# A change to a kernel

A Trainium2 kernel in raw Bass. Each change is traced through the code before it is run; then its result is given, and at the end why.

## The inputs

From the reference program:

~~~python
kernel_name = 'mk_flamingo_gated_d4_seqx_r4_87e1f9'
~~~

The reference program's inputs, by name, type and shape:

~~~text
x: float32 [2, 1024, 256]
ctx_1024: float32 [2, 77, 256]
mask_1x1xSxS2_ik0: int32 [1, 1, 1024, 77]
g_xattn: float32 [4]
g_ffn: float32 [4]
L0_xattn_Wq: float32 [256, 256]
L0_xattn_bq: float32 [256]
L0_xattn_Wk: float32 [256, 256]
L0_xattn_bk: float32 [256]
L0_xattn_Wv: float32 [256, 256]
L0_xattn_bv: float32 [256]
L0_xattn_Wo: float32 [256, 256]
L0_xattn_bo: float32 [256]
L0_ffn_gate_w: float32 [16, 256]
L0_ffn_Wg: float32 [16, 512, 256]
L0_ffn_Wu: float32 [16, 512, 256]
L0_ffn_Wd: float32 [16, 256, 512]
L0_ffn_Ws_g: float32 [512, 256]
L0_ffn_Ws_u: float32 [512, 256]
L0_ffn_Ws_d: float32 [256, 512]
L1_xattn_Wq: float32 [64, 256]
L1_xattn_bq: float32 [64]
L1_xattn_Wk: float32 [64, 256]
L1_xattn_bk: float32 [64]
L1_xattn_Wv: float32 [256, 256]
L1_xattn_bv: float32 [256]
L1_ffn_w1: float32 [1024, 256]
L1_ffn_conv_w: float32 [1024, 1, 3]
L1_ffn_conv_b: float32 [1024]
L1_ffn_w2: float32 [256, 1024]
L2_xattn_W: float32 [256, 256]
L2_xattn_b: float32 [256]
L2_ffn_w_up: float32 [1024, 256]
L2_ffn_w_down: float32 [256, 1024]
L3_xattn_w_q: float32 [256, 256]
L3_xattn_w_k: float32 [256, 256]
L3_xattn_w_v: float32 [256, 256]
L3_xattn_w_o: float32 [256, 256]
L3_ffn_wg: float32 [8, 256]
L3_ffn_w1: float32 [8, 512, 256]
L3_ffn_w3: float32 [8, 512, 256]
L3_ffn_w2: float32 [8, 256, 512]
~~~

## The kernel

This version passes the check below. Parts that the changes do not touch are left out, as marked.

~~~python
from contextlib import ExitStack
import numpy as np
import concourse.bass as bass
from concourse import mybir
F32 = mybir.dt.float32
F32R = mybir.dt.float32r
BF16 = mybir.dt.bfloat16
F16 = mybir.dt.float16
I32 = mybir.dt.int32
U32 = mybir.dt.uint32
ALU = mybir.AluOpType
ACT = mybir.ActivationFunctionType
AX = mybir.AxisListType
P = 128
B, S, D = 2, 1024, 256
NT = B * S // P
TB = S // P
KT = D // P
L = 77
H, HD = 16, 16
# ... lines 21 to 35 left out
def sbuf(nc, ctx, name, shape, dt=F32):
    _used[name] = _used.get(name, 0) + 1
    name = f"{name}_{_used[name]}"
    return ctx.enter_context(nc.sbuf_tensor(name, shape, dt))
def semaphores(nc, ctx, prefix, names):
    made = [ctx.enter_context(nc.semaphore(prefix + n)) for n in names.split()]
    _made.extend(made)
    return made
def lasting_semaphores(nc, ctx, prefix, names):
    return [ctx.enter_context(nc.semaphore(prefix + n)) for n in names.split()]
def reused_semaphores(nc, ctx, prefix, names, old):
    made = []
    for n in names.split():
        was = old.pop(0)
        _made.remove(was)
        made.append(ctx.enter_context(nc.semaphore(prefix + n, num=was.num)))
    return made
def runs_of(sems):
    runs = []
    for n in sorted(sem.num for sem in sems):
        if runs and runs[-1][1] == n:
            runs[-1][1] = n + 1
        else:
# ... lines 59 to 65 stand in the diff
                pool.sem_clear(range(first, end))
    _made.clear()
def constants(nc, ctx, K):
    K.ps = ctx.enter_context(nc.psum_tensor("ps", [P, 8, 512], F32))
    K.x = sbuf(nc, ctx, "x_sb", [P, NT, D])
    K.xn = sbuf(nc, ctx, "xn_sb", [P, NT, D])
    K.ident = sbuf(nc, ctx, "ident", [P, P])
    K.identb = sbuf(nc, ctx, "identb", [P, P], BF16)
    K.zeros = sbuf(nc, ctx, "zeros", [P, D])
    K.ones = sbuf(nc, ctx, "ones", [P, P])
    K.head8 = sbuf(nc, ctx, "head8", [P, 8])
# ... lines 77 to 82 stand in the diff
    K.ctx_nat = sbuf(nc, ctx, "ctx_nat", [L, B, D])
    K.ctxT = sbuf(nc, ctx, "ctxT", [P, KT, B * L])
    K.st = sbuf(nc, ctx, "bn_st", [P, NT, 6])
    K.nv = sbuf(nc, ctx, "norm_vec", [P, 10, NT])
    K.x_in = semaphores(nc, ctx, "x_in", "0 1 2 3")
class Opening:
# ... lines 89 to 96 stand in the diff
                     self.ins["x"][b, h * 512:(h + 1) * 512].rearrange("(t p) d -> p t d", p=P)).then_inc(self.K.x_in[q], 16)
    def sync(self, sp):
        K, ins = self.K, self.ins
        sp.dma_start(K.ctx_nat[:, :, :], ins["ctx_1024"].rearrange("b k d -> k b d")).then_inc(self.ctx_in, 16)
        sp.dma_start(K.gate[:, :, :], ins["gates"].partition_broadcast(P)).then_inc(self.gate_in, 16)
# ... lines 102 to 106 left out
        dst, src, sem = self.mask_load
        sp.dma_start(dst, src).then_inc(sem, 16)
        for dst, src in self.rest[0]:
# ... lines 110 to 112 left out
    def gpsimd(self, pool):
        K, const = self.K, self.const
# ... lines 115 to 126 left out
        for c in range(CHUNKS):
            own = K.own[:, 3 * c:3 * c + 3]
            pool.affine_select(out=own, in_=own, compare_op=ALU.is_ge, fill=0.0,
                               base=c * P - min(c * P // L, H - 3) * L,
                               pattern=[[-L, 3]], channel_multiplier=1).then_inc(const, 1)
        pool.wait_ge(const, 9 + CHUNKS)
        pool.affine_select(out=K.head8[:, :], in_=K.head8[:, :], compare_op=ALU.is_ge, fill=0.0,
                           base=HD - 1, pattern=[[HD, 8]], channel_multiplier=-1).then_inc(const, 1)
        for c in range(CHUNKS):
            own = K.own[:, 3 * c:3 * c + 3]
# ... lines 137 to 142 stand in the diff
        pe.wait_ge(self.const, 8)
        pe.wait_ge(self.ctx_in, 16)
# ... lines 145 to 154 left out
        K = self.K
# ... lines 156 to 164 left out
class Weights:
    def __init__(self, nc, ctx, ins):
        self.nc, self.ctx, self.ins, self.loads = nc, ctx, ins, []
# ... lines 168 to 171 left out
    def rows(self, name):
        src = self.ins[name].rearrange("(k p) o -> p k o", p=P)
        return self.add(name, list(src.shape), src)
    def experts(self, name):
        src = self.ins[name].rearrange("e (k p) o -> p e k o", p=P)
# ... lines 177 to 184 left out
class Rows:
    def __init__(self, nc, ctx, K, tag, groups, made=None):
        self.K, self.groups = K, groups
        self.s_vec, self.s_pow, self.s_shift, self.by_dve, self.by_act = made or semaphores(
            nc, ctx, tag, "vec pow shift by_dve by_act")
    def moments(self, dve, g):
        nv, st = self.K.nv, self.K.st
        lo, hi = self.groups[g]
# ... lines 193 to 206 left out
        lo, hi = self.groups[g]
        pool.wait_ge(self.s_vec, 7 * g + 7)
        pool.tensor_tensor(nv[:, 7, lo:hi], nv[:, 6, lo:hi], self.K.npow[:, lo:hi], ALU.pow).then_inc(self.s_pow, 1)
    def shift(self, dve, g):
        nv = self.K.nv
        lo, hi = self.groups[g]
        dve.wait_ge(self.s_pow, g + 1)
        dve.scalar_tensor_tensor(nv[:, 8, lo:hi], nv[:, 3, lo:hi], -1.0, nv[:, 7, lo:hi], ALU.mult,
                                 ALU.mult).then_inc(self.s_shift, 1)
    def on_pool(self, pool, lo, hi, done):
        K, nv = self.K, self.K.nv
# ... lines 218 to 220 left out
    def on_dve(self, dve, lo, hi):
        K, nv = self.K, self.K.nv
        with dve.Fori(lo, hi) as t:
            dve.tensor_scalar(K.xn[:, t, :], K.x[:, t, :], nv[:, 3, bass.ds(t, 1)], nv[:, 7, bass.ds(t, 1)],
                              ALU.subtract, ALU.mult).then_inc(self.by_dve, 1)
    def on_act(self, act, lo, hi):
        K, nv = self.K, self.K.nv
# ... lines 228 to 232 left out
        self.norm = Rows(nc, ctx, K, "early_rows_", [(0, TB), (TB, NT)])
        self.stat, self.rows = semaphores(nc, ctx, "early_rows_", "stat rows")
# ... lines 235 to 241 left out
def multihead(nc, ctx, K, tag, layer, wq, wk, wv, wo, k_in, v_in, q_in, rest_in, bq=None, bk=None, bvc=None, bo=None,
              mask=None, opening=None, early=None, prefetch=(), ahead=None):
    NC = -(-H * L // P)
    HV = HD + 1
    head0 = [min(c * P // L, H - 3) for c in range(NC)]
    rows = [min(P, H * L - c * P) for c in range(NC)]
    G4 = 4 * L
    RG = 32
    G2 = 2 * L
# ... lines 251 to 256 stand in the diff
    ahead_rows = 4 if first else 0
    with ExitStack() as c:
        kT = sbuf(nc, c, tag + "kT", [P, KT, B * L])
        kblk = sbuf(nc, c, tag + "kblk", [P, B, KT, G2])
        vblk = sbuf(nc, c, tag + "vblk", [P, B, NC, 3, HV])
        vnat = sbuf(nc, c, tag + "vnat", [L, B, D])
        qT = sbuf(nc, c, tag + "qT", [P, KT, S])
# ... lines 264 to 270 left out
        if bo is not None:
            gbo = sbuf(nc, c, tag + "gbo", [P, D])
            bvb = sbuf(nc, c, tag + "bvb", [P, KT, P])
# ... lines 274 to 304 stand in the diff
                    ahead.sync(sp, x_done)
            @block.tensor
# ... lines 307 to 313 stand in the diff
                        elif u < 2:
                            pe.wait_ge(norm.by_dve, t + 1)
# ... lines 316 to 324 stand in the diff
                    pe.wait_ge(s_used, n + 3)
                    for t in (2 * u, 2 * u + 1):
                        for k in range(KT):
# ... lines 328 to 334 stand in the diff
                            m = pe.matmul(ps[:, banks[ct], :], wq[:, k, ct * P:(ct + 1) * P],
                                          K.xnT[:, k, lo:lo + 512], start=(k == 0), stop=(k == KT - 1))
                        m.then_inc(q_ps, 1)
                def values_of_context():
# ... lines 339 to 342 left out
                    m.then_inc(s_vc, 1)
                def scores(n):
# ... lines 345 to 351 stand in the diff
                            m = pe.matmul(ps[:, g, ct * G2:(ct + 1) * G2], qT[r, ct, i * P:(i + 1) * P], kblk[r, b, ct, :],
                                          start=(ct == 0), stop=(ct == KT - 1 and mask is None), skip_group_check=True)
                    if mask is not None:
# ... lines 355 to 383 left out
                def turn_heads(n):
                    pe.wait_ge(on_ready, n + 1)
                    if n:
                        pe.wait_ge(x_done, n)
                    for k in range(KT):
                        m = pe.transpose(ps[:, 7, k * P:(k + 1) * P], on[:, n % 2, k * P:(k + 1) * P], K.ident[:, :])
# ... lines 390 to 395 stand in the diff
                    m.then_inc(y_ready, 1)
                def keys_of_context():
                    for ct in range(KT):
                        for k in range(KT):
                            m = pe.matmul(ps[:, 4, ct * 256:ct * 256 + B * L], wk[:, k, ct * P:(ct + 1) * P],
                                          K.ctxT[:, k, :], start=(k == 0), stop=(k == KT - 1))
                    m.then_inc(s_kv, 1)
                if first:
                    opening.tensor(pe)
                    pe.wait_ge(*k_in)
                    keys_of_context()
                    pe.wait_ge(*v_in)
                    values_of_context()
# ... lines 409 to 442 stand in the diff
                    if n - 1 in SECOND:
                        pe.wait_ge(s_turned, SECOND[n - 1] + 1)
                    if n == TB - 2:
                        pe.wait_ge(s_used, n + 2)
                        queries(1, 0, (0, 1))
# ... lines 448 to 463 stand in the diff
                        pe.wait_ge(q_sb, 8)
                        scores(n + 2)
# ... lines 466 to 474 left out
                if ahead is not None:
                    ahead.tensor_end(pe)
            @block.scalar
            def _(act):
# ... lines 479 to 485 stand in the diff
                    act.activation(K.xnT[:, :, 2 * u * P:(2 * u + 2) * P].rearrange("p k (t c) -> p k t c", t=2),
# ... lines 487 to 493 stand in the diff
                        else:
                            act.activation(dst, ps[:, banks[ct], :], ACT.Identity, bias=bq[:, ct:ct + 1]).then_inc(q_sb, 1)
                def exps(n):
                    act.wait_ge(p_in, n + 1)
                    if n >= 2:
                        act.wait_ge(pt_ps, 3 * (n - 1))
                    act.activation(pr[:, n % 2, :], sm[:, n % 2, :], ACT.Exp).then_inc(p_ready, 1)
                def copy_values():
                    act.wait_ge(s_vc, 1)
                    act.activation(vnat[:, :, :].rearrange("p b d -> p (b d)"), ps[0:L, 5, :], ACT.Copy).then_inc(s_vn, 1)
                def copy_keys():
                    act.wait_ge(s_kv, 1)
                    for ct in range(KT):
                        if bk is None:
                            act.activation(kT[:, ct, :], ps[:, 4, ct * 256:ct * 256 + B * L], ACT.Copy).then_inc(s_kt, 1)
# ... lines 509 to 514 stand in the diff
                    copy_keys()
                    copy_values()
# ... lines 517 to 538 stand in the diff
                    if n == TB - 2:
                        copy_queries(1, 0, (0, 1))
                        copy_queries(1, 1, (2, 3))
                    for r, (lo, hi) in enumerate(rounds):
                        if n and r == 2:
                            act.wait_ge(oT_ps, n)
# ... lines 545 to 568 left out
                act.wait_ge(oT_ps, NT)
                act.activation(oT[:, :], ps[:, 7, 0:D], ACT.Copy).then_inc(oT_sb, 1)
                if ahead is not None:
                    ahead.scalar_end(act)
            @block.gpsimd
# ... lines 574 to 580 stand in the diff
                for g in range(len(norm.groups)):
                    if first or g:
                        norm.root(pool, g)
                if ahead is not None:
                    ahead.gpsimd(pool)
            @block.vector
            def _(dve):
                def keys(b):
                    for ct in range(KT):
                        dve.tensor_tensor(kblk[:, b, ct, :].rearrange("p (h k) -> p h k", h=2),
                                          kT[:, ct, b * L:(b + 1) * L].unsqueeze(1).broadcast_to([P, 2, L]),
                                          K.headpair[:, :].unsqueeze(2).broadcast_to([P, 2, L]), ALU.mult).then_inc(s_kblk, 1)
                def front(n):
# ... lines 594 to 617 left out
                def residual(n):
# ... lines 619 to 625 left out
                    if ahead is not None:
                        stats.then_inc(ahead.stat, 1)
                def statistics(g, lo, hi):
                    dve.wait_ge(K.x_in[g], 16)
                    for t in range(lo, hi):
                        dve.bn_stats(K.st[:, t, :], K.x[:, t, :]).then_inc(s_stat, 1)
# ... lines 632 to 680 stand in the diff
                            dve.wait_ge(norm.by_act, 4)
                        elif n == TB:
# ... lines 683 to 695 left out
        self.K, self.wT, self.wn, self.bc, self.loaded = K, wT, wn, bc, loaded
        self.a, self.cr, self.eo, self.bcb = a, cr, eo, bcb
        self.s_e, self.s_eb, self.s_bc, self.s_a, self.s_ab, self.stat, self.by_pool, self.s_tr, self.s_copied = sems
        self.norm = Rows(None, None, K, "", self.GROUPS, row_sems)
# ... lines 700 to 703 left out
        K, ps = self.K, self.K.ps
# ... lines 705 to 721 left out
        ps = self.K.ps
# ... lines 723 to 735 left out
        K, nv = self.K, self.K.nv
# ... lines 737 to 744 left out
        K = self.K
# ... lines 746 to 753 left out
        K = self.K
# ... lines 755 to 758 left out
    def scores(self, pe, g, bank):
        b = 4 * g // TB
        for i in range(4):
            t = 4 * g + i
            for k in range(KT):
                m = pe.matmul(self.K.ps[:, bank, i * L:(i + 1) * L], self.K.xnT[:, k, t * P:(t + 1) * P],
                              self.a[:, k, b * L:(b + 1) * L], start=(k == 0), stop=(k == KT - 1))
        return m
# ... lines 767 to 773 left out
        self.K, self.tu, self.wv, self.part = K, tu, wv, part
# ... lines 775 to 782 left out
        for dst, src in self.loads:
# ... lines 784 to 806 left out
def align_and_ternary(nc, ctx, K, tag, side, tw, layer, prefetch, after):
    F, FT, W = tw.F, tw.FT, 512
    NG = B * S // W
    ps = K.ps
    with ExitStack() as c:
# ... lines 812 to 839 left out
        def rounded_by_act(n):
# ... lines 841 to 847 stand in the diff
                for dst, src, sem in prefetch:
                    sp.dma_start(dst, src).then_inc(sem, 16)
            @block.tensor
            def _(pe):
# ... lines 852 to 869 left out
                def scores(g):
                    pe.wait_ge(a_turned, 2 * g)
                    if g == 3:
                        pe.wait_ge(a_tb, 2)
                    side.scores(pe, g, SCORES[g]).then_inc(a_ps, 1)
# ... lines 875 to 1390 left out
        self.K, self.E, self.gw, self.gw_in, self.xn_dram = K, E, gw, gw_in, xn_dram
        self.norm = Rows(nc, ctx, K, tag + "n_", self.GROUPS)
        self.lgT = sbuf(nc, ctx, tag + "lgT", [96, 512])
        self.n_out = 4 * 16
        self.stat, self.tr, self.turned, self.lg_ps, self.lg_sb, self.l_ps, self.rows_out = semaphores(
            nc, ctx, tag, "stat tr turned lg_ps lg_sb l_ps rows_out")
    def sync(self, sp, x_done):
        K = self.K
# ... lines 1399 to 1409 left out
        for g, (lo, hi) in enumerate(self.GROUPS[:4]):
# ... lines 1411 to 1420 left out
        lo, hi = self.GROUPS[4]
# ... lines 1422 to 1442 left out
        K, ps = self.K, self.K.ps
# ... lines 1444 to 1472 left out
        K = self.K
# ... lines 1474 to 1480 left out
        K = self.K
        def copy_rows(u):
            act.wait_ge(self.tr, u + 1)
            act.activation(K.xnT[:, :, 2 * u * P:(2 * u + 2) * P],
                           K.ps[:, u - 4, :].rearrange("p (k c) -> p k c", k=KT), ACT.Copy).then_inc(self.turned, 1)
# ... lines 1486 to 1494 left out
        self.NTILE = (2 * B * S + E * (P - 1)) // P
        NTILE = self.NTILE
# ... lines 1497 to 1543 left out
        self.K, self.wqn, self.wk, self.wv, self.bq, self.bk, self.bv, self.loaded = K, wqn, wk, wv, bq, bk, bv, loaded
        self.norm = Rows(nc, ctx, K, tag + "n_", self.GROUPS)
# ... lines 1546 to 1552 left out
        self.gate = K.gate[:, 0, layer:layer + 1]
    def keys_tensor(self, pe):
        K, ps, QK = self.K, self.K.ps, self.QK
# ... lines 1556 to 1572 left out
        ps, QK = self.K.ps, self.QK
# ... lines 1574 to 1582 left out
    def turn_rows(self, pe, u, *free):
        K = self.K
        pe.wait_ge(self.norm.by_act, 2 * u + 2)
        for sem, n in free:
            pe.wait_ge(sem, n)
        for t in (2 * u, 2 * u + 1):
            for k in range(KT):
                m = pe.transpose(K.ps[:, 6 + u % 2, (2 * k + t % 2) * P:(2 * k + t % 2 + 1) * P],
                                 K.xn[:, t, k * P:(k + 1) * P], K.ident[:, :])
        m.then_inc(self.tr, 1)
    def copy_rows(self, act, u):
        K = self.K
        act.wait_ge(self.tr, u + 1)
        act.activation(K.xnT[:, :, 2 * u * P:(2 * u + 2) * P],
                       K.ps[:, 6 + u % 2, :].rearrange("p (k c) -> p k c", k=KT), ACT.Copy).then_inc(self.turned, 1)
    def scores(self, pe, g, *free):
        K, b = self.K, g * 512 // S
        pe.wait_ge(self.turned, 2 * g + 2)
        for sem, n in free:
            pe.wait_ge(sem, n)
        for k in range(KT):
            m = pe.matmul(K.ps[0:L, g % 2, :], self.a[:, k, b * L:(b + 1) * L], K.xnT[:, k, g * 512:(g + 1) * 512],
                          start=(k == 0), stop=(k == KT - 1))
        m.then_inc(self.s_ps, 1)
# ... lines 1607 to 1623 left out
        K = self.K
# ... lines 1625 to 1637 left out
        self.K, self.wneg, self.xd, self.act_s = K, wneg, xd, act_s
        self.side, self.tw, self.free = side, tw, free
        F, FT = self.F, self.FT
        self.norm = Rows(nc, ctx, K, tag + "n_", self.GROUPS)
# ... lines 1642 to 1659 left out
        self.qT = sbuf(nc, ctx, tag + "qT", [P, 2, F], BF16)
# ... lines 1661 to 1665 left out
        self.part = sbuf(nc, ctx, tag + "part", [P, 2, 32])
# ... lines 1667 to 1671 left out
        self.gate = K.gate[:, 1, layer:layer + 1]
# ... lines 1673 to 1675 left out
    def hidden(self, b, f):
        if b == 1 and f < 4:
            return self.K.xnT[:, f // 2, (f % 2) * S:(f % 2 + 1) * S]
        if b == 1:
            return self.late[:, f - 4, :]
        return self.act_s[:, f, :]
    def sync(self, sp):
        for dst, src in self.loads:
# ... lines 1684 to 1719 left out
    def moments(self, dve, g):
        dve.wait_ge(self.stat, self.GROUPS[g][1])
        self.norm.moments(dve, g)
# ... lines 1723 to 1726 left out
        lo, hi = self.GROUPS[g]
# ... lines 1728 to 1746 left out
    def turn_rows(self, pe, u, *free):
        for sem, n in free:
            pe.wait_ge(sem, n)
        pe.wait_ge(self.s_deq, 2 * u + 2)
        for t in (2 * u, 2 * u + 1):
            for k in range(KT):
                m = pe.transpose(self.K.ps[:, self.bank(u), (2 * k + t % 2) * P:(2 * k + t % 2 + 1) * P],
                                 self.xd[:, t, k * P:(k + 1) * P], self.K.ident[:, :])
        m.then_inc(self.x_ps, 1)
# ... lines 1756 to 1762 left out
        hi = self.xh[u // 4][:, :, cols]
# ... lines 1764 to 1817 left out
    def down(self, pe, b, i, *free):
        n = b * TB + i
        pe.wait_ge(self.u_sb, n + 1)
        for sem, count in free:
            pe.wait_ge(sem, count)
        for f in range(self.FT):
            m = pe.matmul(self.K.ps[:, 6 + i % 2, 0:D], self.qT[:, i % 2, f * P:(f + 1) * P], self.q2[:, f, :],
                          start=(f == 0), stop=(f == self.FT - 1))
        m.then_inc(self.y_ps, 1)
# ... lines 1827 to 1853 left out
        K, n = self.K, b * TB + i
# ... lines 1855 to 1885 left out
def expert_choice_ffn(nc, ctx, K, tag, ahead, buf, layer, acc_dram, nxt, make_bit, make_side, next_weights, old, cleared):
# ... lines 1887 to 1891 left out
    ps = K.ps
# ... lines 1893 to 1895 left out
    with ExitStack() as c:
# ... lines 1897 to 1922 left out
        out_dma = semaphores(nc, c, tag, "out_dma0 out_dma1")
        acc_in = semaphores(nc, c, tag, "acc_in0 acc_in1 acc_in2 acc_in3")
        w_in, d_in = buf.w_in, buf.d_in
# ... lines 1926 to 1932 stand in the diff
                             K.x[:, 2 * FIRST:NT, :]).then_inc(x_kept, 16)
# ... lines 1934 to 1943 left out
                with sp.Fori(1, E // 2) as pair:
                    e = 2 * pair
                    for p in range(2):
# ... lines 1947 to 1950 left out
                        dst, src, sem = buf.down_load(e + p, p)
# ... lines 1952 to 2036 left out
            def down(pe, n, p, w):
                pe.wait_ge(h_sb, n + 3)
                pe.wait_ge(y_sb, n + 1)
                for j in range(2):
                    for f in range(FT):
                        m = pe.matmul(ps[:, 4 + p, j * D:(j + 1) * D], hT[p][:, f, j * P:(j + 1) * P], w[:, f, :],
                                      start=(f == 0), stop=(f == FT - 1))
                m.then_inc(y_ps, 1)
# ... lines 2045 to 2405 left out
                def hidden(n, p):
                    dve.wait_ge(ge_sb, n + 2)
                    dve.wait_ge(u_ps, n + 1)
                    dve.wait_ge(y_ps, n + 1)
                    dve.tensor_tensor(hT[p][:, :, :].rearrange("p a c -> p (a c)"), ge[p][:, :],
                                      ps[:, 2:4, :].rearrange("p a c -> p (a c)"), ALU.mult).then_inc(h_sb, 1)
# ... lines 2412 to 2457 left out
                def moments(q):
                    dve.wait_ge(acc_in[q], 16)
                    for t in range(4 * q, 4 * q + 4):
                        dve.bn_stats(K.st[:, t, :], K.x[:, t, :]).then_inc(nxt.stat, 1)
                    dve.wait_ge(nxt.stat, 4 * q + 4)
                    nxt.norm.moments(dve, q)
# ... lines 2464 to 2577 left out
def top2_ffn(nc, ctx, K, tag, ahead, layer, w1, w3, w2, n_up, w2_loads):
    E, F, TOP = 8, 512, 2
    FT = F // P
    ps = K.ps
    NTILE = ahead.NTILE
    xn_dram, out_rows = ahead.xn_dram, ahead.out_rows
    gate = K.gate[:, 1, layer:layer + 1]
    with ExitStack() as r:
# ... lines 2586 to 2590 left out
        both = sbuf(nc, r, tag + "both", [P, NT, E], BF16)
# ... lines 2592 to 2595 left out
        hi = sbuf(nc, r, tag + "hi", [P, TOP, NT])
        lo = sbuf(nc, r, tag + "lo", [P, TOP, NT], F16)
        gwt = sbuf(nc, r, tag + "gwt", [P, 3, TOP, NT])
        part = sbuf(nc, r, tag + "part", [P, 3, TOP, NT], BF16)
# ... lines 2600 to 2613 left out
        (step, far, ratio, oh_rdy, rank_ps, cells, slot_ps, take_rdy, give_rdy, w_rdy, w_ps, te_rdy, xt_ps, xt_sb, h1_ps,
         up_ps, silu, h_sb, w_sb, y_ps, y_sb, w2_in, yo_free) = semaphores(
            nc, r, tag, "step far ratio oh_rdy rank_ps cells slot_ps take_rdy give_rdy w_rdy w_ps te_rdy xt_ps xt_sb "
            "h1_ps up_ps silu h_sb w_sb y_ps y_sb w2_in yo_free")
        x_in, y_out = K.rows_taken, K.rows_given
# ... lines 2619 to 2625 stand in the diff
                    sp.dma_start(dst, src).then_inc(w2_in, 16)
                sp.wait_ge(ahead.rows_out, ahead.n_out)
                sp.wait_ge(w2_in, 16 * len(w2_loads))
            @block.gpsimd
# ... lines 2630 to 2655 left out
            def _(pe):
# ... lines 2657 to 2684 left out
                def expert_of(j):
                    where = te[0:1, j:j + 1] if isinstance(j, int) else te[0:1, bass.ds(j, 1)]
                    return pe.value_load(where, min_val=0, max_val=E - 1)
# ... lines 2688 to 2694 left out
                def down(j, p, e):
                    pe.wait_ge(h_sb, j + 3)
                    pe.wait_ge(y_sb, j + 2)
                    for f in range(FT):
                        m = pe.matmul(ps[:, Y_BANK, 0:D], hid[p][:, f * P:(f + 1) * P], w2[:, e, f, :],
                                      start=(f == 0), stop=(f == FT - 1))
                    m.then_inc(y_ps, 1)
                def slot_weights():
                    pe.wait_ge(w_rdy, 1)
                    for n in range(TOP):
                        for t in range(NT):
                            m = pe.matmul(ps[:, WEIGHT, 0:3 * NTILE], in_lane[:, n, :, t],
# ... lines 2707 to 2718 stand in the diff
                        pe.wait_ge(xt_sb, j + 2)
                        turn(p, there)
                    if before:
                        down(j - 1, 1 - p, expert_of(j - 1))
# ... lines 2723 to 2734 left out
                tile(2, 0, True, 48)
                with pe.Fori(1, (NTILE - 3) // 2) as k:
# ... lines 2737 to 2743 stand in the diff
                act.wait_ge(far, 1)
                act.activation(vec[:, 3, :], vec[:, 2, :], ACT.Exp).then_inc(ratio, 1)
                def expert_of(j):
                    where = te[0:1, j:j + 1] if isinstance(j, int) else te[0:1, bass.ds(j, 1)]
                    return act.value_load(where, min_val=0, max_val=E - 1)
# ... lines 2749 to 2755 left out
                def tile(j, p):
                    gated(j, p)
                    e = expert_of(j + 2)
                    copy_weights(p, 0, e)
                    act.wait_ge(up_ps, j + 1)
                    copy_weights(p, 1, e)
# ... lines 2762 to 2776 left out
            def _(dve):
# ... lines 2778 to 2853 left out
                def hidden(j, p):
                    dve.wait_ge(silu, j + 3)
                    dve.wait_ge(up_ps, j + 1)
                    dve.wait_ge(y_ps, j + 1)
                    dve.tensor_tensor(hid[p][:, :], s1[p][:, :], ps[:, UP3[p], :], ALU.mult).then_inc(h_sb, 1)
                def give_back(j, p):
                    dve.wait_ge(y_ps, j + 3)
                    dve.wait_ge(yo_free, j + 1)
                    of_tile = weight[:, j:j + 1] if isinstance(j, int) else weight[:, bass.ds(j, 1)]
                    dve.tensor_scalar(yo[p][:, :], ps[:, Y_BANK, 0:D], of_tile, None, ALU.mult).then_inc(y_sb, 1)
# ... lines 2864 to 2869 left out
                def tile(j, p, before, more):
                    hidden(j, p)
                    if more:
                        copy_turned(j + 2, p)
                    if before:
                        give_back(j - 1, 1 - p)
# ... lines 2876 to 2880 left out
                with dve.Fori(0, (NTILE - 3) // 2) as k:
# ... lines 2882 to 2888 stand in the diff
    with ExitStack() as ctx:
        constants(nc, ctx, K)
        K.row_gathered = lasting_semaphores(nc, ctx, "row_gathered", "0 1")
        K.row_scattered = lasting_semaphores(nc, ctx, "row_scattered", "0 1")
        K.rows_taken = lasting_semaphores(nc, ctx, "rows_taken", "0 1")
        K.rows_given = lasting_semaphores(nc, ctx, "rows_given", "0 1")
        (early_in, cleared) = lasting_semaphores(nc, ctx, "early_", "in cleared")
        K.room = sbuf(nc, ctx, "room", [P, 4, 1024])
# ... lines 2897 to 2904 left out
        with ExitStack() as front:
            early = Weights(nc, front, ins)
# ... lines 2907 to 2918 left out
            with ExitStack() as sub:
                k_in, v_in, q_in, rest_in = semaphores(nc, sub, "w0_", "k v q rest")
# ... lines 2921 to 2931 left out
                old = [sem for sem in _made[lasting:] if not sem.name.startswith("load_")]
# ... lines 2933 to 2955 left out
        gate_in, K.experts_in = semaphores(nc, ctx, "experts_", "gate in")
# ... lines 2957 to 3010 left out
~~~

## The check

Each version is built for the chip and then run in the instruction-level simulator with its race detector on. The run must end, and the outputs must be finite and agree with the reference within bounds. A version can fail by a data race, a semaphore race, a deadlock, NaN or inf, wrong values, a read of memory that it has not written, or a refusal by the build. The simulator fills memory that was never written with NaN and refuses most reads of bytes that still belong to an earlier tile. The race detector takes semaphore waits and drains, with what follows from them, as order. Queue order serves between TensorE's matmuls and transposes, except in the row-tile case below; on another engine it does not order a compute instruction's write after an earlier compute instruction's read, whatever the distance. It also counts as data races, when nothing orders them, two engines on one PSUM bank and 32-partition quadrant, reads included; two matmuls from different row tiles of one tiling mode into one bank and quadrant; and two Pool instructions in which different Q7 cores both read or both write the same 16 partitions, the cores being counted from each operand's start partition. A wait on an engine's compute instruction covers its earlier compute instructions. Most reads of SBUF or PSUM bytes last written under another tensor's name are refused, padding included.

## Change 1, to the kernel above

~~~diff
--- before.py
+++ after.py
@@ -59,7 +59,7 @@
             runs.append([n, n + 1])
     return runs
 def clear_semaphores(nc):
-    with nc.Block() as block:
+    with nc.Block(no_gpsimd_drain=True) as block:
         @block.gpsimd
         def _(pool):
             for first, end in runs_of(_made):
@@ -77,6 +77,7 @@
     K.headmask = sbuf(nc, ctx, "headmask", [P, 4])
     K.headpair = sbuf(nc, ctx, "headpair", [P, 2])
     K.own = sbuf(nc, ctx, "own", [P, CHUNKS * 3])
+    K.again = sbuf(nc, ctx, "again", [L, 3, L])
     K.powers = sbuf(nc, ctx, "powers", [P, 2, NT])
     K.npow, K.hpow = K.powers[:, 0, :], K.powers[:, 1, :]
     K.gate = sbuf(nc, ctx, "gates", [P, 2, 4])
@@ -89,8 +90,8 @@
     def __init__(self, nc, ctx, K, ins, first, second, third, rest):
         self.K, self.ins, self.mask_load = K, ins, None
         self.first, self.second, self.third, self.rest = first, second, third, rest
-        self.const, self.ctx_in, self.gate_in, self.tr, self.identb, self.turned, self.gates, self.heads = semaphores(
-            nc, ctx, "load_", "const ctx gate tr identb turned gates heads")
+        self.const, self.ctx_in, self.gate_in, self.tr, self.identb, self.turned, self.gates, self.heads, self.again = semaphores(
+            nc, ctx, "load_", "const ctx gate tr identb turned gates heads again")
     def quarter(self, sp, q):
         b, h = q // 2, q % 2
         sp.dma_start(self.K.x[:, 4 * q:4 * q + 4, :],
@@ -137,6 +138,7 @@
             pool.affine_select(out=own, in_=own, compare_op=ALU.is_ge, fill=0.0,
                                base=L - 1 - c * P + min(c * P // L, H - 3) * L,
                                pattern=[[L, 3]], channel_multiplier=-1).then_inc(const, 1)
+        pool.tensor_copy(K.again[:, :, :], K.ident[0:L, 0:L].unsqueeze(1).broadcast_to([L, 3, L])).then_inc(self.again, 1)
         pool.wait_ge(const, 10 + 2 * CHUNKS)
     def tensor(self, pe):
         K = self.K
@@ -251,6 +253,8 @@
     rounds = [(0, 4), (4, 8), (8, NC)]
     ps = K.ps
     first = opening is not None
+    QB, ROWS_BANK = (4, 5, 4, 5), (6, 7, 4, 5)
+    HALF = NC // 2
     SECOND = {1: 4, 2: 5, 3: 6, 4: 7}
     groups = [(4 * g, 4 * g + 4) for g in range(4)]
     norm = Rows(nc, ctx, K, tag + "n_", groups) if first else early.norm
@@ -274,31 +278,19 @@
         if mask is not None:
             mi = sbuf(nc, c, tag + "mi", [P, TB, L], I32)
             mb = sbuf(nc, c, tag + "mb", [P, TB, L], BF16)
-        (s_mask, s_stat, s_kv, s_kt, s_tr, s_turned, s_kblk, s_vc, s_vblk, s_bvb, s_bo, s_gbo, s_bias, q_ps, q_sb,
+        (s_mask, s_stat, s_kv, s_kt, s_tr, s_turned, s_kblk, s_vc, s_vp, s_vblk, s_bvb, s_bo, s_gbo, s_bias, q_ps, q_sb,
          s_ready, s_used, sh_step, p_in, p_ready, pt_ps, pt_sb, o_ready, n_step, on_ready, oT_ps, oT_sb, y_ready,
-         x_done, s_vn, s_put) = semaphores(
-            nc, ctx, tag, "mask stat kv kt tr turned kblk vc vblk bvb bo gbo bias q_ps q_sb "
-            "s_ready s_used sh_step p_in p_ready pt_ps pt_sb o_ready n_step on_ready oT_ps oT_sb y_ready x_done vn put")
+         x_done, s_vn) = semaphores(
+            nc, ctx, tag, "mask stat kv kt tr turned kblk vc vp vblk bvb bo gbo bias q_ps q_sb "
+            "s_ready s_used sh_step p_in p_ready pt_ps pt_sb o_ready n_step on_ready oT_ps oT_sb y_ready x_done vn")
         gate = K.gate[:, 0, layer:layer + 1]
         KBLK = KT + (mask is not None)
-        pieces = []
-        for h in range(H):
-            for part in range(h * L // P, (h * L + L - 1) // P + 1):
-                lo, hi = max(h * L, part * P), min(h * L + L, (part + 1) * P)
-                pieces.append((h, part, lo, hi))
-        with nc.Block() as block:
+        with nc.Block(no_gpsimd_drain=True) as block:
             @block.sync
             def _(sp):
-                def place_values():
-                    sp.wait_ge(s_vblk, 2)
-                    sp.wait_ge(s_vn, 1)
-                    for h, part, lo, hi in pieces:
-                        sp.dma_start(vblk[lo - part * P:hi - part * P, :, part, h - head0[part], 0:HD],
-                                     vnat[lo - h * L:hi - h * L, :, h * HD:(h + 1) * HD]).then_inc(s_put, 16)
                 if first:
                     opening.mask_load = (mi[:, :, :], mask.rearrange("(t p) k -> p t k", p=P), s_mask)
                     opening.sync(sp)
-                place_values()
                 for dst, src, sem in prefetch:
                     sp.dma_start(dst, src).then_inc(sem, 16)
                 if ahead is not None:
@@ -307,7 +299,7 @@
             def _(pe):
                 def turn_rows(u):
                     if u >= 2:
-                        pe.wait_ge(s_turned, u - 1)
+                        pe.wait_ge(q_sb, KT * (u - 1))
                     for t in (2 * u, 2 * u + 1):
                         if not first:
                             pe.wait_ge(early.rows, t + 1)
@@ -316,9 +308,26 @@
                         else:
                             pe.wait_ge(norm.by_act, t - 3)
                         for k in range(KT):
-                            m = pe.transpose(ps[:, 6 + u % 2, (2 * k + t % 2) * P:(2 * k + t % 2 + 1) * P],
+                            m = pe.transpose(ps[:, ROWS_BANK[u], (2 * k + t % 2) * P:(2 * k + t % 2 + 1) * P],
                                              K.xn[:, t, k * P:(k + 1) * P], K.ident[:, :])
                     m.then_inc(s_tr, 1)
+                def first_queries(u):
+                    pe.wait_ge(s_turned, u + 1)
+                    for ct in range(KT):
+                        for k in range(KT):
+                            m = pe.matmul(ps[:, QB[u], ct * 256:(ct + 1) * 256], wq[:, k, ct * P:(ct + 1) * P],
+                                          K.xnT[:, k, 2 * u * P:(2 * u + 2) * P], start=(k == 0), stop=(k == KT - 1))
+                        m.then_inc(q_ps, 1)
+                def place_values():
+                    pe.wait_ge(s_vn, 1)
+                    pe.wait_ge(s_turned, 2)
+                    again = K.again[:, :, :].rearrange("l h k -> l (h k)")
+                    for part in range(NC):
+                        w, h = rows[part], head0[part]
+                        m = pe.matmul(ps[0:w, 6 + part // HALF, part % HALF * 96:(part % HALF + 1) * 96].rearrange("p (b c) -> p b c", b=B),
+                                      again[:, part * P % L:part * P % L + w], vnat[:, :, h * HD:(h + 3) * HD], start=True, stop=True)
+                        if part % HALF == HALF - 1:
+                            m.then_inc(s_vp, 1)
                 def turn_second(n):
                     u = SECOND[n]
                     pe.wait_ge(norm.by_act, ahead_rows + 2 * u - 6)
@@ -328,7 +337,7 @@
                             m = pe.transpose(ps[:, 2 * k + t % 2, 0:P], K.xn[:, t, k * P:(k + 1) * P], K.ident[:, :])
                     m.then_inc(s_tr, 1)
                 def queries(b, half, banks):
-                    pe.wait_ge(s_turned, 4 * b + 2 * half + 2)
+                    pe.wait_ge(s_turned, 6 + 2 * half)
                     lo = b * S + half * 512
                     for ct in range(KT):
                         for k in range(KT):
@@ -345,7 +354,7 @@
                     b, i = n // TB, n % TB
                     if n:
                         pe.wait_ge(s_used, n)
-                    pe.wait_ge(q_sb, 4 * b + (2 if i < 4 else 4))
+                    pe.wait_ge(q_sb, 4 * KT + 2 * KT * b if b else KT * (i // 2 + 1))
                     for ct in range(KT):
                         for g in range(4):
                             r = slice(g * RG, (g + 1) * RG)
@@ -390,6 +399,8 @@
                     m.then_inc(oT_ps, 1)
                 def project(n):
                     pe.wait_ge(oT_sb, n + 1)
+                    if n == 0 and bo is not None:
+                        pe.wait_ge(s_gbo, 1)
                     for k in range(KT):
                         m = pe.matmul(ps[:, 7, D:2 * D], oT[:, k * P:(k + 1) * P], wo[:, k, :],
                                       start=(k == 0), stop=(k == KT - 1))
@@ -409,34 +420,29 @@
                     turn_rows(0)
                     turn_rows(1)
                     pe.wait_ge(*q_in)
+                    pe.wait_ge(s_kt, KT)
+                    first_queries(0)
+                    pe.wait_ge(opening.identb, 1)
                 else:
+                    pe.wait_ge(*k_in)
+                    keys_of_context()
                     turn_rows(0)
-                    pe.wait_ge(*k_in)
                     turn_rows(1)
-                    keys_of_context()
                     values_of_context()
-                queries(0, 0, (0, 1))
-                if not first:
-                    turn_rows(2)
-                    turn_rows(3)
+                    pe.wait_ge(s_kt, KT)
+                    first_queries(0)
                 pe.wait_ge(s_kblk, KBLK)
+                scores(0)
+                pe.wait_ge(s_vn, 1)
+                first_queries(1)
                 if first:
-                    pe.wait_ge(opening.identb, 1)
-                scores(0)
-                if bo is not None:
-                    pe.wait_ge(*rest_in)
-                    pe.wait_ge(s_bvb, 1)
-                    pe.wait_ge(s_vn, 1)
-                    for k in range(KT):
-                        m = pe.matmul(ps[:, 5, 0:D], bvb[:, k, :], wo[:, k, :], start=(k == 0), stop=(k == KT - 1))
-                    m.then_inc(s_bo, 1)
-                if first:
-                    turn_rows(2)
-                    turn_rows(3)
-                pe.wait_ge(s_turned, 4)
-                queries(0, 1, (6, 7))
+                    pe.wait_ge(opening.again, 1)
+                place_values()
+                turn_rows(2)
+                turn_rows(3)
                 scores(1)
-                pe.wait_ge(s_kt, KT)
+                first_queries(2)
+                first_queries(3)
                 for n in range(NT):
                     if ahead is not None:
                         ahead.tensor_ready(pe, n)
@@ -448,16 +454,20 @@
                         queries(1, 1, (2, 3))
                     elif 0 < n < NT - 2:
                         scores(n + 2)
-                    if n == 0 and bo is not None:
-                        pe.wait_ge(s_gbo, 1)
+                    if n == 0:
+                        pe.wait_ge(q_sb, 4 * KT)
                     turn(n, (0, 1))
                     if n:
                         turn_heads(n - 1)
                     else:
                         scores(2)
-                        pe.wait_ge(s_put, 16 * len(pieces))
-                        pe.wait_ge(s_vn, 1)
-                        pe.wait_ge(q_sb, 4)
+                        pe.wait_ge(s_vblk, 3)
+                        if bo is not None:
+                            pe.wait_ge(*rest_in)
+                            pe.wait_ge(s_bvb, 1)
+                            for k in range(KT):
+                                m = pe.matmul(ps[:, 7, D:2 * D], bvb[:, k, :], wo[:, k, :], start=(k == 0), stop=(k == KT - 1))
+                            m.then_inc(s_bo, 1)
                     turn(n, (2,))
                     if n == TB - 2:
                         pe.wait_ge(s_kblk, KBLK + KT)
@@ -479,7 +489,7 @@
                 def copy_rows(u):
                     act.wait_ge(s_tr, u + 1)
                     act.activation(K.xnT[:, :, 2 * u * P:(2 * u + 2) * P],
-                                   ps[:, 6 + u % 2, :].rearrange("p (k c) -> p k c", k=KT), ACT.Copy).then_inc(s_turned, 1)
+                                   ps[:, ROWS_BANK[u], :].rearrange("p (k c) -> p k c", k=KT), ACT.Copy).then_inc(s_turned, 1)
                 def copy_second(n):
                     u = SECOND[n]
                     act.wait_ge(s_tr, u + 1)
@@ -487,7 +497,7 @@
                                    ps[:, 0:4, 0:P].rearrange("p (k t) c -> p k t c", k=KT), ACT.Copy).then_inc(s_turned, 1)
                 def copy_queries(b, half, banks):
                     for ct in range(KT):
-                        act.wait_ge(q_ps, 4 * b + 2 * half + ct + 1)
+                        act.wait_ge(q_ps, 4 * KT + KT * half + ct + 1)
                         dst = qT[:, ct, half * 512:(half + 1) * 512]
                         if bq is None:
                             act.activation(dst, ps[:, banks[ct], :], ACT.Copy).then_inc(q_sb, 1)
@@ -509,6 +519,14 @@
                         else:
                             act.activation(kT[:, ct, :], ps[:, 4, ct * 256:ct * 256 + B * L], ACT.Identity,
                                            bias=bk[:, ct:ct + 1]).then_inc(s_kt, 1)
+                def copy_first_queries(u):
+                    for ct in range(KT):
+                        act.wait_ge(q_ps, KT * u + ct + 1)
+                        dst, src = qT[:, ct, 2 * u * P:(2 * u + 2) * P], ps[:, QB[u], ct * 256:(ct + 1) * 256]
+                        if bq is None:
+                            act.activation(dst, src, ACT.Copy).then_inc(q_sb, 1)
+                        else:
+                            act.activation(dst, src, ACT.Identity, bias=bq[:, ct:ct + 1]).then_inc(q_sb, 1)
                 if first:
                     opening.scalar(act)
                     act.wait_ge(*k_in)
@@ -517,22 +535,22 @@
                     copy_rows(0)
                     copy_rows(1)
                     act.wait_ge(*q_in)
-                    copy_queries(0, 0, (0, 1))
+                    copy_first_queries(0)
                     act.wait_ge(norm.s_shift, 1)
                     norm.on_act(act, 4, 6)
                     norm.on_act(act, 6, TB)
-                    copy_rows(2)
-                    copy_rows(3)
                 else:
+                    copy_keys()
                     copy_rows(0)
                     copy_rows(1)
-                    copy_keys()
+                    copy_first_queries(0)
                     copy_values()
-                    copy_queries(0, 0, (0, 1))
-                    copy_rows(2)
-                    copy_rows(3)
+                copy_first_queries(1)
                 exps(0)
-                copy_queries(0, 1, (6, 7))
+                copy_rows(2)
+                copy_rows(3)
+                copy_first_queries(2)
+                copy_first_queries(3)
                 for n in range(NT):
                     if n + 1 < NT:
                         exps(n + 1)
@@ -574,7 +592,6 @@
             def _(pool):
                 if first:
                     opening.gpsimd(pool)
-                pool.memset(vblk[:, :, :, :, 0:HD], 0.0).then_inc(s_vblk, 1)
                 for b in range(B):
                     m = pool.tensor_copy(vblk[:, b, :, :, HD].rearrange("p c j -> p (c j)"), K.own[:, :])
                 m.then_inc(s_vblk, 1)
@@ -632,49 +649,62 @@
                 def moments(g):
                     dve.wait_ge(s_stat, 4 * g + 4)
                     norm.moments(dve, g)
+                def place_values():
+                    for n in range(2):
+                        parts = slice(n * HALF, (n + 1) * HALF)
+                        own = K.own[:, 3 * HALF * n:3 * HALF * (n + 1)].rearrange("p (c j) -> p c j", j=3)
+                        dve.wait_ge(s_vp, n + 1)
+                        for b in range(B):
+                            src = ps[:, 6 + n, 0:HALF * 96].rearrange("p (c b j d) -> p b c j d", b=B, j=3, d=HD)
+                            m = dve.tensor_tensor(vblk[:, b, parts, :, 0:HD], src[:, b, :, :, :],
+                                                  own.unsqueeze(3).broadcast_to([P, HALF, 3, HD]), ALU.mult)
+                        m.then_inc(s_vblk, 1)
                 if first:
                     opening.vector(dve)
                     statistics(0, 0, 4)
                     moments(0)
+                    dve.wait_ge(norm.s_pow, 1)
+                    norm.on_dve(dve, 0, 4)
                     dve.wait_ge(s_kt, KT)
                     keys(0)
-                    dve.wait_ge(norm.s_pow, 1)
-                    norm.on_dve(dve, 0, 4)
                     statistics(1, 4, 8)
                     moments(1)
                     dve.wait_ge(s_mask, 16)
                     dve.tensor_scalar(mb[:, :, :], mi[:, :, :], 0, -3e38, ALU.is_equal, ALU.mult).then_inc(s_kblk, 1)
+                    norm.shift(dve, 1)
+                    front(0)
+                    place_values()
                     dve.wait_ge(*rest_in)
                     dve.tensor_copy(bvb[:, :, :], bvc[:, :].unsqueeze(2).broadcast_to([P, KT, P])).then_inc(s_bvb, 1)
+                    front(1)
+                    statistics(2, 8, 12)
+                    moments(2)
+                    keys(1)
+                else:
+                    dve.wait_ge(s_kt, KT)
+                    keys(0)
+                    dve.wait_ge(early.stat, NT)
+                    norm.moments(dve, 1)
                     norm.shift(dve, 1)
                     front(0)
-                    statistics(2, 8, 12)
-                    moments(2)
-                    dve.wait_ge(s_bo, 1)
-                    dve.tensor_tensor(gbo[:, :], ps[:, 5, 0:D], bo[:, :], ALU.add).then_inc(s_gbo, 1)
-                    dve.wait_ge(s_gbo, 1)
-                    dve.wait_ge(opening.gates, 1)
-                    dve.tensor_scalar(gbo[:, :], gbo[:, :], gate, None, ALU.mult).then_inc(s_gbo, 1)
-                    dve.wait_ge(s_gbo, 2)
-                    front(1)
-                    norm.shift(dve, 2)
-                    keys(1)
-                else:
-                    dve.wait_ge(early.stat, NT)
-                    norm.moments(dve, 1)
-                    dve.wait_ge(s_kt, KT)
-                    keys(0)
-                    norm.shift(dve, 1)
-                    front(0)
+                    place_values()
                     keys(1)
                     front(1)
                 for n in range(NT):
                     if n + 2 < NT:
                         front(n + 2)
                     if first and n == 0:
+                        norm.shift(dve, 2)
+                        dve.wait_ge(s_bo, 1)
+                        dve.tensor_tensor(gbo[:, :], ps[:, 7, D:2 * D], bo[:, :], ALU.add).then_inc(s_gbo, 1)
+                        dve.wait_ge(s_gbo, 1)
+                        dve.wait_ge(opening.gates, 1)
+                        dve.tensor_scalar(gbo[:, :], gbo[:, :], gate, None, ALU.mult).then_inc(s_gbo, 1)
+                        dve.wait_ge(s_gbo, 2)
+                    elif first and n == 1:
                         statistics(3, 12, 16)
                         moments(3)
-                    if first and n == 1:
+                    elif first and n == 2:
                         norm.shift(dve, 3)
                     if bo is not None:
                         if n == 4:
@@ -841,7 +871,7 @@
             return sum(on_act(m) for m in range(n))
         def rounded_by_dve(n):
             return n - rounded_by_act(n)
-        with nc.Block() as block:
+        with nc.Block(no_gpsimd_drain=True) as block:
             @block.sync
             def _(sp):
                 sp.wait_ge(tw.s_set, 20)
@@ -1926,7 +1956,7 @@
         gat, scat = K.row_gathered, K.row_scattered
         gate = K.gate[:, 1, layer:layer + 1]
         LAST = FIRST + E
-        with nc.Block() as block:
+        with nc.Block(no_gpsimd_drain=True) as block:
             @block.sync
             def _(sp):
                 sp.dma_start(acc_dram[FIRST * W:B * S, :].rearrange("(t p) d -> p t d", p=P),
@@ -2619,7 +2649,7 @@
         UP1, UP3, Y_BANK, X_BANK = (0, 1), (2, 3), 6, 7
         TOTAL, RANK, SLOT, WEIGHT = 4, 5, 6, 5
         assert NTILE % 2
-        with nc.Block() as block:
+        with nc.Block(no_gpsimd_drain=True) as block:
             @block.sync
             def _(sp):
                 for dst, src in w2_loads:
@@ -2707,12 +2737,14 @@
                                           in_w[:, n, t, :, :].rearrange("p a j -> p (a j)"),
                                           start=(n == 0 and t == 0), stop=(n == TOP - 1 and t == NT - 1))
                     m.then_inc(w_ps, 1)
-                def tile(j, p, before, there, between=None):
+                def tile(j, p, before, there, between=None, early=False):
                     pe.wait_ge(xt_sb, j + 1)
                     pe.wait_ge(silu, j + 1)
                     up(j, p, 0, UP1, h1_ps)
                     if between is not None:
                         between()
+                    if early:
+                        down(j - 1, 1 - p, expert_of(j - 1))
                     pe.wait_ge(h_sb, j + 1)
                     up(j, p, 1, UP3, up_ps)
                     if there is not None:
@@ -2737,7 +2769,7 @@
                     tile(2 * k + 1, 1, True, 16 * k + 32)
                     tile(2 * k + 2, 0, True, 16 * k + 48)
                 tile(NTILE - 2, 1, True, None)
-                tile(NTILE - 1, 0, True, None)
+                tile(NTILE - 1, 0, False, None, early=True)
                 down(NTILE - 1, 0, expert_of(NTILE - 1))
             @block.scalar
             def _(act):
@@ -2882,7 +2914,8 @@
                     tile(2 * k + 1, 1, True, True)
                     tile(2 * k + 2, 0, True, True)
                 tile(NTILE - 2, 1, True, False)
-                tile(NTILE - 1, 0, True, False)
+                give_back(NTILE - 2, 1)
+                hidden(NTILE - 1, 0)
                 give_back(NTILE - 1, 0)
 def flamingo(nc, ins, out):
     K = Core()
~~~

### Trace

1. Hunks, in order.
- `clear_semaphores` and four other blocks get `no_gpsimd_drain=True`.
- New SBUF tensor `K.again` [77, 3, 77] and new semaphore `again`.
- `Opening.gpsimd`: a new `pool.tensor_copy` from `K.ident` into `K.again`.
- New constants `QB=(4,5,4,5)`, `ROWS_BANK=(6,7,4,5)`, `HALF=5` (NC = ceil(1232/128) = 10).
- `s_put` and the DMA placement are removed, `s_vp` is added.
- PE: `turn_rows` changes its wait and banks; `first_queries` and `place_values` (banks 6, 7) are new; the counts in `queries` and `scores` change; `project(0)` waits on `s_gbo`; the bias matmul moves to bank 7.
- ACT: `copy_first_queries` is new, the order changes.
- Pool: the memset of `vblk` goes, with one `s_vblk` increment.
- DVE: `place_values` is new, the `gbo` steps move to n == 0.
- `top2_ffn`: the second-last tile's `down` and `give_back` come earlier.

2. The Pool copy into `K.again`. It reads `K.ident[0:L, 0:L]`. The writer of `ident` is in left-out lines; the tensor engine waits `const >= 8` before its transposes. The printed `pool.wait_ge(const, 9 + CHUNKS)` stands before the new copy, so earlier counted Pool writes are complete. Its neighbours write `K.own` and `head8`, other tensors. The following `pool.wait_ge(const, 10 + 2 * CHUNKS)` still counts correctly, since the copy increments `again`, not `const`. The PE reads `again` after `pe.wait_ge(opening.again, 1)`. The read-after-write closes. The copy stands between the last `affine_select` and that wait and touches none of their bytes.

3. Operands of PE `place_values`. `again` flat is [77, 231]. Column offsets `part*128 % 77`: 0, 51, 25, 76, 50, 24, 75, 49, 23, 74. The largest end is 76+128 = 204, within 231. `rows[9]` = 1232 − 1152 = 80. `head0[9]` = min(14, 13) = 13, so `vnat` columns 208:256, in bounds. The output is 96 columns per part, 480 per bank, under 512. For part 9 the row 1152 lies in head 14 at key 74; the matmul gives key (74+p) % 77 for three heads and `own` picks the head. The values agree with the old placement.

4. Part 9 writes only `ps[0:80, 7, 384:480]`, but the DVE reads `ps[:, 7, 0:480]` on all 128 partitions. Do partitions 80:128 of columns 384:480 hold written data? `turn_rows(1)` wrote bank `ROWS_BANK[1]` = 7, columns 0:512 on all partitions, under the same tensor `ps`. They are finite normalized rows. For c = 9 the second select has base 76 − 1152 + 1001 = −75, so j = 2 keeps p ≤ 79, and `own` is zero above. Finite times zero is zero, so neither NaN nor an unwritten read arises.

5. Counts of `q_ps`/`q_sb`. Four `first_queries` give 2 each, 8 in all. `copy_queries(1, half)` waits 8 + 2·half + ct + 1 = 9..12, matching. `scores(n)` for b = 0 waits 2·(i//2+1): 2, 2, 4, 4, 6, 6, 8, 8, the tile pair it reads. For b = 1 it waits 12. The retained `pe.wait_ge(q_sb, 8)` is weaker than before but `scores` then waits 12. `queries(1, half)` waits `s_turned >= 6 + 2·half`, as before. These agree.

6. Bank 4. Keys are written, copied (`s_kt`), and `first_queries(0)` waits `s_kt >= KT`. The matmul for ct = 1 writes columns 256:512 of bank 4 after `q_ps` reached 1. ACT `copy_first_queries(0)` at ct = 0 waits only `q_ps >= KT * u + ct + 1` = 1 and reads `ps[:, 4, 0:256]`. Does anything order that read against the PE's ct = 1 matmuls?

7. PE side: in `first_queries`, the loop runs ct = 0, `m.then_inc(q_ps, 1)`, then ct = 1 at once into `ps[:, QB[u], 256:512]`; no wait on `q_sb` lies between. ACT side: the ct = 0 activation waits for 1, which covers only the ct = 0 matmuls. Before it stand `copy_rows(1)` (waits `s_tr >= 2`) and `act.wait_ge(*q_in)`, none of which follows the ct = 1 matmuls. The old `queries` used `banks[ct]`, a separate bank per ct, so this pair did not exist. The Trainium skill, "PSUM — Partial Sum Buffer", states that two engines on one bank and quadrant collide even at disjoint columns. Both accesses cover all 128 partitions of bank 4. The pair is unordered on every schedule: a bank conflict between PE write and ACT read, first met at u = 0 of the first attention layer, and again for u = 1, 2, 3.

8. Could a deadlock come earlier? First layer: PE `turn_rows(0)`, `(1)` wait `by_dve`; DVE now runs `on_dve` before `s_kt`, which removes a dependence. ACT copies keys, values, rows 0 and 1; `first_queries(0)` waits `s_turned >= 1`. All are met, so the run reaches the pair of step 7.

9. Later waits. `scores(0)` needs `s_kblk >= 3`: `keys(0)` gives 2, the mask step 1. `place_values` on PE waits `s_turned >= 2`, freeing banks 6 and 7. `turn_rows(2)` waits `q_sb >= 2` for bank 4, `turn_rows(3)` waits `q_sb >= 4` for bank 5. `first_queries(2)` waits `s_turned >= 3`. ACT runs `exps(0)` before `copy_rows(2)`; `front(0)` needs `scores(0)`, issued earlier. No cycle appears in the printed lines; the body of `front` is left out.

10. `s_vblk >= 3` is one Pool increment plus two DVE ones, the full count. The bias matmul into bank 7 follows it, so the DVE reads of bank 7 are over. `turn(0, (0, 1))` comes before that wait; its banks are in left-out lines. With `gbo`, the DVE reads `ps[:, 7, D:2*D]`, while `turn_heads(0)` writes bank 7 after `on_ready >= 1`, a later DVE increment if the loop order holds; that part is not printed.

11. `top2_ffn` tail, j = NTILE−1. Early `down(j−1)` waits `h_sb >= j+2` and `y_sb >= j+1`. DVE `give_back(NTILE−2)` waits `y_ps >= NTILE+1`, given by that `down`, then `hidden(NTILE−1)` waits `up_ps`, given afterwards. The order is acyclic.

12. `no_gpsimd_drain=True`: the Trainium skill does not say what it drops. It acts at block ends, after the pair of step 7, and is accepted as a keyword or not by the builder; no printed line decides that.

13. Weighing. The bank 4 conflict between the ct = 1 matmuls of `first_queries(0)` and the ct = 0 copy in `copy_first_queries(0)` is certain on every schedule and is met early in the first block. Faults from the missing drain are only possible and come later. The forecast is a data race by PSUM bank conflict.

Verdict before the run: it fails with a data race (chance of passing: 12 in 100).

### Result

The version failed with a data race.

~~~text
PsumBankConflict: PSUM bank conflict (core 0): Activation READ(ps) and the earlier PE WRITE(ps) both use PSUM bank 4, partitions 0-31, and nothing orders them: the earlier instruction is PE instruction #24 and engine Activation is only synchronized with PE instructions through #22.
Prior Instruction I-131 :  PE Matmult out=[dt.float32@ps_set+2304:[[4096, 128], [1, 256]]] in=[dt.float32@xnT_sb_1_set+2048:[[4096, 128], [1, 256]], dt.float32@w_L0_xattn_Wq_1_set+384:[[512, 128], [1, 128]]] start_tensor_calc=False stop_tensor_calc=True tile_size=(128, 128) tile_position=(0, 0)  update:S[a0_q_ps]++1
Current Instruction I-1115 : ACT Activation wait:S[a0_q_ps]>=1 out=[dt.float32@a0_qT_1_set:[[2048, 128], [1, 256]]] in=[dt.float32@ps_set+2048:[[4096, 128], [1, 256]], dt.float32@w_L0_xattn_bq_1_set:[[2, 128], [1, 1]], 1, 0] func=ActivationFunctionType.Identity  update:S[a0_q_sb]++1
~~~

## Trying a fix

Step 7 found this fault: I-131 is the `ct = 1` matmul of `first_queries(0)`, I-1115 the `ct = 0` copy, waiting only for `a0_q_ps` 1 on bank 4. The copy's wait must count both matmul groups of its bank, for every `u`.

~~~diff
--- before.py
+++ after.py
@@ -522,5 +522,5 @@
                 def copy_first_queries(u):
                     for ct in range(KT):
-                        act.wait_ge(q_ps, KT * u + ct + 1)
+                        act.wait_ge(q_ps, KT * (u + 1))
                         dst, src = qT[:, ct, 2 * u * P:(2 * u + 2) * P], ps[:, QB[u], ct * 256:(ct + 1) * 256]
                         if bq is None:
~~~

For each `u` both copies now wait until both column halves of `QB[u]` are written. The tensor engine issues the two halves without waiting on `q_sb` between them, so no cycle arises, and all totals stay. Later writes to banks 4 and 5 already wait for both copies. What remains is a fault that this one hid: the moved `gbo` steps, left-out bank numbers in `turn`, or the dropped drain at block ends. Chance of passing: 77 in 100.

The patched version passed the check.

The run confirms that ordering each copy after both column halves of its bank ends the conflict; the patched version was not run on a chip. The patch cures the fault for every `u`. It gives up the overlap of the first copy with the second half's matmuls, which was itself the conflict, and no part of the change. Giving each `ct` its own bank would also remove this pair, but it would take back the packing and need its own waits for the second bank; it was not run. The hidden fault that the forecast allowed for did not show; the `gbo`, `top2_ffn` and drain hunks had no run of their own.

## Why change 1 failed

The rule is in the Trainium skill, "PSUM — Partial Sum Buffer": two engines must be kept in order per bank and quadrant, not per address. Before the change, a wait per `ct` was enough, because `banks[ct]` made the group counted by the wait the last writer of the bank being read. By that page a chip would be harmed where the accesses overlap: a collision error and wrong data read (not run).

The trace in hindsight. Steps 6 and 7 decided it and hold. Steps 2, 9 and 10 rested partly on left-out lines (the writer of `ident`, `front`, the banks of `turn`), and step 12 left open whether the builder takes the keyword. The run got past the build, so `no_gpsimd_drain=True` is accepted. The patched version differs from the failing one only in the count of one wait, so the check finds no fault in `K.again`, the bank 7 reads of step 4, `gbo`, or the `top2_ffn` tail; that settles nothing about the chip. The trace named no second fault, and none showed.

To carry over. When a change packs several matmul groups that had a PSUM bank each into column ranges of one bank, recount the order between the reader and every group in that bank and quadrant, not only the group whose columns it reads. Each group must be covered by the reader's wait or must itself wait for the read.
